# A change to a kernel

A Trainium2 kernel in raw Bass. Each change is traced through the code before it is run; then its result is given, and at the end why.

## The inputs

From the reference program:

~~~python
kernel_name = 'mk_prb_d1_jaxref_r8_0b5f7f'
~~~

The reference program's inputs, by name, type and shape:

~~~text
L0_attn_x: float32 [16, 256, 128]
L0_attn_Wqkv: float32 [128, 384]
L0_attn_bqkv: float32 [384]
L0_attn_Wout: float32 [128, 128]
L0_attn_bout: float32 [128]
L0_attn_omega: float32 [2, 16, 8, 32]
L0_attn_quad_nodes: float32 [2]
L0_attn_quad_weights: float32 [2]
L0_ffn_gamma_x: float32 [128]
L0_ffn_gamma_slot: float32 [128]
L0_ffn_slot_embeds: float32 [8, 64, 128]
L0_ffn_w1: float32 [128, 512]
L0_ffn_w2: float32 [512, 128]
~~~

## The kernel

This version passes the check below. Parts that the changes do not touch are left out, as marked.

~~~python
from contextlib import ExitStack
import concourse.bass as bass
from concourse import mybir
F32 = mybir.dt.float32
F32R = mybir.dt.float32r
F16 = mybir.dt.float16
BF16 = mybir.dt.bfloat16
ALU = mybir.AluOpType
ACT = mybir.ActivationFunctionType
AX_X = mybir.AxisListType.X
B, T, C = 16, 256, 128
HEADS, HD = 16, 8
R, M = 2, 32
GROUPS = HEADS // 4
QUADS = 4
TILES = T // 128
SLOTS = 512
NCH = SLOTS // 128
HID = 512
MCH = HID // 128
# ... lines 21 to 30 left out
def count(b, per, extra):
    i, u = b
    if isinstance(i, int):
        return (2 * i + u) * per + extra
    return i * (2 * per) + (u * per + extra)
# ... lines 36 to 38 left out
def after(eng, sem, value):
    if isinstance(value, int) and value <= 0:
        return
    eng.wait_ge(sem, value)
# ... lines 43 to 64 left out
def build(nc, x, Wqkv, bqkv, Wout, bout, omega, nodes, weights, gamma_x, gamma_slot, slot_embeds,
          w1, w2, out):
    with ExitStack() as ctx:
# ... lines 68 to 80 left out
        w1_hi = sb("w1_hi", [128, HID], F32R)
        w1_lo = sb("w1_lo", [128, HID], F32R)
        w2_sb = sb("w2_sb", [128, MCH, 128])
# ... lines 84 to 89 left out
        se_rows = sb("se_rows", [128, NCH, 128])
        se_n = sb("se_n", [128, NCH, 128])
# ... lines 92 to 113 left out
        junk = sb("junk", [128, NCH, C])
# ... lines 115 to 126 left out
        ctx_sb = sb("ctx_sb", [128, 2, T])
# ... lines 128 to 134 left out
        comb_t = sb("comb_t", [128, NCH, T])
        slot_rs = sb("slot_rs", [128, 2, 2])
        slot_v = sb("slot_v", [128, NCH, 128])
        slot_hi = sb("slot_hi", [128, SLOTS], F32R)
        slot_lo = sb("slot_lo", [128, SLOTS], F32R)
        hid_t = sb("hid_t", [128, MCH, SLOTS])
        proc = sb("proc", [128, NCH, 129])
# ... lines 142 to 146 left out
        x01 = pb("x01", [128, 2, 512])
        x23 = pb("x23", [128, 2, 512])
# ... lines 149 to 218 left out
        cx_ok = sem("cx_ok")
        cs_ok = sem("cs_ok")
        ct_ok = sem("ct_ok")
# ... lines 222 to 240 left out
        sll_ok = sem("sll_ok")
        hd_ok = sem("hd_ok")
        ge_ok = sem("ge_ok")
# ... lines 244 to 254 left out
        def home(b, g):
            if is_row(b, B - 1):
                return (x01, p_s)[g][:, :, 384:512]
            if g == 1 and is_row(b, B - 2):
                return x23[:, 1, 0:256].rearrange("p (j t) -> p j t", j=TILES)
            if g == 1:
                return x01[:, 1, 0:256].rearrange("p (j t) -> p j t", j=TILES)
            return p_s[:, :, 384:512]
        def heads_out(b):
            return p_t if is_row(b, B - 1) else x23
# ... lines 265 to 290 left out
        def _(sp):
# ... lines 292 to 316 left out
            def spread(dst, src, n):
                return sp.dma_start(dst[:, :], src.rearrange("(a n) -> a n", a=1).broadcast_to([dst.shape[0], n]))
# ... lines 319 to 323 left out
            for dst, src in ((gx_col, gamma_x), (gs_col, gamma_slot)):
                sp.dma_start(dst[:, :], src.rearrange("(a n) -> a n", n=1)).then_inc(d_gs, 16)
# ... lines 326 to 330 left out
            sp.dma_start(w2_sb[:, :, :], w2.rearrange("(c p) d -> p c d", p=128)).then_inc(d_late, 16)
# ... lines 332 to 342 left out
            def row(b, first, nxt, nxt2):
                if nxt2:
# ... lines 345 to 358 left out
        def _(pool):
# ... lines 360 to 363 left out
            for dst, src, got in ((weight_c, weights, d_wt), (node_c, nodes, d_col)):
                for h in range(2):
                    pool.dma_start(dst[64 * h:64 * h + 64, :],
# ... lines 367 to 394 left out
            def place_v(b):
                hold(pool, qkvs_ok, count(b, 1, 1))
                hold(pool, cx_ok, count(b, 4, -4))
# ... lines 398 to 421 left out
            pool.tensor_tensor(w1_lo[:, :], w1_f[:, :], w1_hi[:, :].bitcast(F32), ALU.subtract).then_inc(w1_split, 1)
            def first_row():
                b, b1 = (0, 0), (0, 1)
                residual(b1)
                squares(pool, b1)
                mask_b(b, 0)
                mask_b(b, 1)
                place_v(b1)
                mask_b(b, 2)
                mask_b(b, 3)
                qk_apply(pool, b1)
                hold(pool, qkn_ok, count(b1, 1, 1))
                hold(pool, d_st, count(b1, 16, 0))
                pool.tensor_copy(stacked(2), parted()).then_inc(stcp_ok, 1)
                stack_low(pool, b1)
                mask_b(b, 4)
                mask_b(b, 5)
            def row(b, first, nxt, nxt2):
                b1, bp = step(b, 1), step(b, -1)
# ... lines 441 to 443 left out
                mask_pair(bp, 6)
                mask_pair(bp, 7)
                if nxt:
                    residual(b1)
                    squares(pool, b1)
                mask_b(b, 0)
                mask_b(b, 1)
                if nxt:
                    qk_apply(pool, b1)
                    stack_low(pool, b1)
                mask_b(b, 2)
                mask_b(b, 3)
                if nxt:
                    place_v(b1)
# ... lines 458 to 465 left out
        def _(act):
# ... lines 467 to 473 left out
            def xt_high(b):
                after(act, tr_ok, count(b, 1, 1))
                src = x23 if is_row(b, 1) else x01
# ... lines 477 to 484 left out
            def feature_exp(b, g):
                after(act, cl_ok, count(b, 4, g + 1))
                after(act, sb_ok, count(b, 8, 2 * g - 2))
                k = 2 * g % 4
                nc.scalar.activation(feat[:, k:k + 2, :], arg[:, k:k + 2, :], ACT.Exp,
                                     bias=f_bias[:, 0:1]).then_inc(fe_ok, 1)
            def evac_b(b, p):
                after(act, sb_ok, count(b, 8, p + 1))
                after(act, cx_ok, count(b, 4, p // 2 - 3))
                nc.scalar.activation(s_sb[:, p, 1, :], (p_s, p_t)[p % 2][:, 1, 0:384], ACT.Copy).then_inc(eb_ok, 1)
            def evac_pair(b, p):
                after(act, sa_ok, count(b, 8, p + 1))
                after(act, sb_ok, count(b, 8, p + 1))
                after(act, cx_ok, count(b, 4, p // 2 - 3))
                nc.scalar.activation(s_sb[:, p, :, :], (p_s, p_t)[p % 2][:, :, 0:384], ACT.Copy).then_inc(ev_ok, 1)
            def ctx_copy(b, g):
                after(act, cx_ok, count(b, 4, 2 * g + 2))
                after(act, ct_ok, count(b, 1, 0))
                nc.scalar.activation(ctx_sb[:, g, :].rearrange("p (j t) -> p j t", j=TILES), home(b, g),
                                     ACT.Copy).then_inc(cs_ok, 1)
            def attn_copy(b):
                after(act, ab_ok, count(b, 1, 1))
                after(act, wo_ok, count(b, 1, 0))
                nc.scalar.activation(attn_t[:, :], heads_out(b)[:, 1, 0:T], ACT.Copy).then_inc(as_ok, 1)
            def dispatch_exp(b):
                for j in range(TILES):
                    after(act, shd_ok, count(b, 2, j + 1))
                    nc.scalar.activation(disp[:, j, :], x01[:, j, :], ACT.Exp).then_inc(ed_ok, 1)
            def combine_exp(b):
                after(act, shc_ok, count(b, 1, 1))
                nc.scalar.activation(comb_t[:, :, :], x23[:, :, :], ACT.Exp).then_inc(ec_ok, 1)
# ... lines 516 to 525 stand in the diff
                                     x01[:, h, 0:256].rearrange("p (c d) -> p c d", d=C), ACT.Copy).then_inc(prs_ok, 1)
            def spread(dst, src, n):
                return act.dma_start(dst[:, :], src.rearrange("(a n) -> a n", a=1).broadcast_to([dst.shape[0], n]))
            first = x[0:T, :].rearrange("(a p) c -> p a c", p=64)
            act.dma_start(xin[64:128, 0, :, :], first[:, 1:3, :]).then_inc(d_x[0], 16)
            spread(node_b, nodes, R).then_inc(d_feat, 16)
            act.dma_start(wqkv_f[:, :], Wqkv).then_inc(d_qkv, 16)
            spread(bqkv_bc, bqkv, 3 * C).then_inc(d_rows, 16)
            b0, b1 = (0, 0), (0, 1)
            nc.scalar.preload_act_table_set(LN_EXP)
            ln_root(b0)
            for h in range(2):
                act.wait_ge(d_se[h], 16)
                for c in (2 * h, 2 * h + 1):
                    last = nc.scalar.activation(junk[:, c, :], se_rows[:, c, :], ACT.Square,
                                                accum_out=small[:, CS, c:c + 1])
                if h == 0:
                    xt_high(b0)
            last.then_inc(se_ss, 1)
            act.wait_ge(se_cl, 1)
            nc.scalar.activation(small[:, CT_, 4:8], small[:, CT_, 0:4], ACT.Ln).then_inc(se_a, 1)
            act.wait_ge(se_a, 1)
# ... lines 548 to 554 left out
            nc.scalar.activation(se_hi[:, :], x01[:, 1, :], ACT.Copy, scale=g_col[:, 0:1]).then_inc(se_h, 1)
            nc.scalar.preload_act_table_set(LN_EXP)
            qk_root(b0)
# ... lines 558 to 563 left out
            last.then_inc(om_s, 1)
            stack_high(b0)
            nc.scalar.activation(stacked(2), parted(), ACT.Copy).then_inc(stcp_ok, 1)
            act.wait_ge(om_s, 1)
            for r in range(R):
                last = nc.scalar.activation(omega_part(omega_f, r), omega_part(omega_f, r), ACT.Copy,
                                            scale=om_scale[:, r:r + 1])
            last.then_inc(om_s, 1)
            act.wait_ge(d_w1, 16)
            nc.scalar.activation(w1_hi[:, :], w1_f[:, :], ACT.Copy, scale=gx_col[:, 0:1]).then_inc(w1_s, 1)
            act.wait_ge(w1_s, 1)
            nc.scalar.activation(w1_f[:, :], w1_f[:, :], ACT.Copy, scale=gx_col[:, 0:1]).then_inc(w1_s, 1)
            def first_row():
                b, b2 = b0, step(b0, 2)
                dispatch_exp(b)
                ln_root(b1)
                combine_exp(b)
                xt_high(b1)
                slots_high(b)
                act.wait_ge(f_ok, 1)
                feature_exp(b, 0)
                feature_exp(b, 1)
# ... lines 586 to 595 stand in the diff
                proc_copy(b, 0)
                proc_copy(b, 1)
                feature_exp(b, 2)
                xt_high(b2)
                stack_high(b1)
                feature_exp(b, 3)
                evac_b(b, 4)
                evac_b(b, 5)
            def row(b, first, nxt, nxt2):
                if first:
                    first_row()
                    return
# ... lines 608 to 636 stand in the diff
                if nxt:
                    proc_copy(b, 0)
                    proc_copy(b, 1)
                    attn_copy(bp)
                feature_exp(b, 2)
                feature_exp(b, 3)
                if not nxt:
                    proc_copy(b, 0)
                    proc_copy(b, 1)
                if nxt2:
                    xt_high(b2)
                evac_b(b, 4)
                evac_b(b, 5)
                if not nxt:
                    attn_copy(bp)
            run_rows(act, row)
            last_row = (B // 2 - 1, 1)
            act.wait_ge(sb_ok, 8 * B - 1)
            nc.scalar.activation(s_sb[:, 6, 1, :], p_s[:, 1, 0:384], ACT.Copy).then_inc(te_ok, 1)
            ctx_copy(last_row, 0)
            ctx_copy(last_row, 1)
            attn_copy(last_row)
            act.wait_ge(o2_ok, B)
            v = out[(B - 1) * T:B * T, :].rearrange("(a p) c -> p a c", p=64)
            act.dma_start(v[:, 1:3, :], out_sb[64:128, 1, :, :]).then_inc(d_out[1], 16)
        @block.vector
        def _(dve):
            def newton(src, y, t, w, done, base, extra):
                ys, ts = small[:, y, 0:w], small[:, t, 0:w]
                nc.vector.scalar_tensor_tensor(ts, ys, -0.5, ys, ALU.mult, ALU.mult).then_inc(done, 1)
                after(dve, done, count(base, 3, extra - 2))
                nc.vector.tensor_tensor(ts, ts, small[:, src, 0:w], ALU.mult).then_inc(done, 1)
# ... lines 669 to 679 stand in the diff
                last.then_inc(ln_s, 1)
                after(dve, ln_s, count(b, 3, 2))
                nc.vector.tensor_scalar(small[:, VE, 0:2], mv[:, :, 1], LN_EPS, None, ALU.add)
                nc.vector.tensor_scalar(small[:, VE, 2:4], mv[:, :, 1], VAR_FLOOR, None, ALU.max).then_inc(ln_s, 1)
            def ln_newton(b):
                after(dve, ln_a, count(b, 2, 2))
                after(dve, ln_s, count(b, 3, 3))
                newton(VE, VY, VT, 4, ln_n, b, 3)
            def ln_scale(b):
                after(dve, sl_ok, count(b, 2, -2))
                for j in range(TILES):
                    last = nc.vector.tensor_scalar(xg[:, b[1], j, 0:C], xin[:, b[1], j, :], mv[:, j, 0:1],
                                                   small[:, VT, 2 + j:3 + j], ALU.subtract, ALU.mult)
                last.then_inc(xg_ok, 1)
                for j in range(TILES):
                    last = nc.vector.tensor_scalar(small[:, SG, j:j + 1], small[:, VT, j:j + 1],
                                                   small[:, VE, 2 + j:3 + j], small[:, VT, 2 + j:3 + j],
                                                   ALU.mult, ALU.mult)
                last.then_inc(sg_ok, 1)
            def xt_low(b):
                after(dve, xth_ok, count(b, 1, 1))
                src = x23 if is_row(b, 1) else x01
                nc.vector.tensor_tensor(xt_lo[:, b[1], :], src[:, 0, 0:T], xt_hi[:, b[1], :].bitcast(F32),
                                        ALU.subtract).then_inc(xtl_ok, 1)
            def qkv_bias(b):
# ... lines 705 to 707 left out
                for j in range(TILES):
                    after(dve, qkv_ok, count(b, 2, j + 1))
                    last = nc.vector.scalar_tensor_tensor(qkv[:, j, :], x23[:, j, 0:384], small[:, SG, j:j + 1],
                                                          bqkv_bc[:, :], ALU.mult, ALU.add)
                last.then_inc(qkvs_ok, 1)
            def qk_norms(b):
                after(dve, sq_ok, count(b, 1, 1))
                nc.vector.tensor_reduce(small[:, NQ, :], qk_sq[:, :, :].rearrange("p j (h d) -> p (j h) d", d=HD),
                                        AX_X, ALU.add).then_inc(red_ok, 1)
                after(dve, red_ok, count(b, 2, 1))
                nc.vector.tensor_scalar(small[:, NM, :], small[:, NQ, :], NORM_FLOOR, None,
                                        ALU.max).then_inc(red_ok, 1)
            def qk_newton(b):
                after(dve, qk_a, count(b, 2, 2))
                after(dve, red_ok, count(b, 2, 2))
                newton(NM, NY, NT, 64, qk_nw, b, 3)
            def clip(b, g):
                after(dve, ft_ok, count(b, 4, g + 1))
                after(dve, fg_ok, count(b, 4, g + 1))
                after(dve, fe_ok, count(b, 4, g - 1))
                k = 2 * g % 4
                nc.vector.tensor_scalar(arg[:, k:k + 2, :], (p_s, p_t)[g % 2][:, :, :], f_low[:, 0:1], f_high[:, 0:1],
                                        ALU.max, ALU.min).then_inc(cl_ok, 1)
            def evac_a(b, p):
                after(dve, sa_ok, count(b, 8, p + 1))
# ... lines 733 to 738 stand in the diff
                for j in range(TILES):
                    last = nc.vector.tensor_scalar(
                        den[:, j, :].rearrange("p (g k q) -> p g q k", g=2, q=QUADS),
                        t[:, :, j, :, HD:HD + 10:9], DEN_FLOOR, None, ALU.max)
                last.then_inc(dn_ok, 1)
                after(dve, dn_ok, count(b, 1, 1))
                nc.vector.reciprocal(rden[:, :, :], den[:, :, :]).then_inc(rd_ok, 1)
                after(dve, rd_ok, count(b, 1, 1))
                after(dve, ab_ok, count(b, 1, 0))
                for a in range(4):
                    rows = t[:, a // 2, :, :, v_col(a):v_col(a) + HD]
                    rn = rden[:, :, QUADS * a:QUADS * a + QUADS].rearrange("p j (q d) -> p j q d", d=1).broadcast_to(
                        [128, TILES, QUADS, HD])
                    last = nc.vector.tensor_tensor(
                        attn[:, :, 32 * a:32 * a + 32].rearrange("p j (q d) -> p j q d", d=HD), rows, rn, ALU.mult)
                last.then_inc(at_ok, 1)
            def token_maximum(b, j):
                after(dve, lt_ok, count(b, 2, 0))
                after(dve, lg_ok, count(b, 2, j + 1))
                nc.vector.tensor_scalar(log_sb[:, j, :], x01[:, j, :], 1.0, LOWEST, ALU.mult, ALU.max,
                                        accum_out=maxima[:, 4 + j:5 + j]).then_inc(lc_ok, 1)
            def slot_maxima(b):
                for h in range(2):
                    after(dve, lt_ok, count(b, 2, h + 1))
                    nc.vector.tensor_reduce(maxima[:, 2 * h:2 * h + 2], x23[:, h, :].rearrange("p (c t) -> p c t", t=T),
                                            AX_X, ALU.max).then_inc(mx_ok, 1)
            def slots_norm(b, half):
                after(dve, sl_ok, count(b, 2, half + 1))
                v = x01[:, half, 0:258].rearrange("p (c d) -> p c d", d=129)
                nc.vector.reciprocal(slot_rs[:, half, :], v[:, :, C]).then_inc(slr_ok, 1)
                after(dve, slr_ok, count(b, 2, half + 1))
                rs = slot_rs[:, half, :].rearrange("p (c d) -> p c d", d=1).broadcast_to([128, 2, C])
                nc.vector.tensor_tensor(slot_v[:, 2 * half:2 * half + 2, :], v[:, :, 0:C], rs,
                                        ALU.mult).then_inc(slv_ok, 1)
            def slots_low(b):
                after(dve, slh_ok, count(b, 1, 1))
                nc.vector.tensor_tensor(slot_lo[:, :], x01[:, 0, :], slot_hi[:, :].bitcast(F32),
                                        ALU.subtract).then_inc(sll_ok, 1)
            def add_experts(b):
                after(dve, fi_ok, count(b, 1, 1))
                v = x23[:, 0, 0:258].rearrange("p (j d) -> p j d", d=129)
                nc.vector.reciprocal(comb_rs[:, :], v[:, :, C]).then_inc(rf_ok, 1)
                after(dve, rf_ok, count(b, 1, 1))
                after(dve, xr_ok, count(b, 1, 1))
                for j in range(TILES):
                    last = nc.vector.scalar_tensor_tensor(ffn_res[:, b[1], j, :], v[:, j, 0:C], comb_rs[:, j:j + 1],
                                                          xres[:, b[1], j, :], ALU.mult, ALU.add)
                last.then_inc(o1_ok, 1)
            def add_attention(b):
                after(dve, wo_ok, count(b, 1, 1))
                after(dve, o1_ok, count(b, 1, 1))
                after(dve, d_out[b[1]], landed(b, 0))
                nc.vector.tensor_tensor(out_sb[:, b[1], :, :],
                                        heads_out(b)[:, 1, 256:512].rearrange("p (j c) -> p j c", j=2), ffn_res[:, b[1], :, :],
                                        ALU.add).then_inc(o2_ok, 1)
            b0, b1 = (0, 0), (0, 1)
# ... lines 795 to 800 stand in the diff
            dve.wait_ge(d_qkv, 16)
            nc.vector.tensor_copy(wqkv_hi[:, :], wqkv_f[:, :]).then_inc(wq_split, 1)
            dve.wait_ge(wq_split, 1)
            nc.vector.tensor_tensor(wqkv_lo[:, :], wqkv_f[:, :], wqkv_hi[:, :].bitcast(F32),
                                    ALU.subtract).then_inc(wq_split, 1)
            xt_low(b0)
            dve.wait_ge(se_ss, 1)
            nc.vector.tensor_scalar(small[:, CT_, 0:4], small[:, CS, 0:4], NORM_FLOOR, None, ALU.max).then_inc(se_cl, 1)
            dve.wait_ge(se_a, 2)
            ys, ts = small[:, CT_, 8:12], small[:, CT_, 12:16]
            nc.vector.scalar_tensor_tensor(ts, ys, -0.5, ys, ALU.mult, ALU.mult).then_inc(se_nw, 1)
            dve.wait_ge(se_nw, 1)
            nc.vector.tensor_tensor(ts, ts, small[:, CT_, 0:4], ALU.mult).then_inc(se_nw, 1)
            dve.wait_ge(se_nw, 2)
            nc.vector.scalar_tensor_tensor(ts, ts, 1.5, ys, ALU.add, ALU.mult).then_inc(se_nw, 1)
            dve.wait_ge(d_feat, 16)
            dve.wait_ge(d_wt, 32)
            nc.vector.tensor_scalar(node_b2[:, :], node_b[:, :], 0.0, 2.0, ALU.max, ALU.mult)
            nc.vector.tensor_scalar(weight_pos[:, :], weight_c[:, :], 0.0, 1.0 / M, ALU.max, ALU.mult).then_inc(f_in, 1)
            dve.wait_ge(se_nw, 3)
            nc.vector.tensor_tensor(se_n[:, :, :], se_rows[:, :, :],
                                    small[:, CT_, 12:16].rearrange("p (c a) -> p c a", a=1).broadcast_to([128, NCH, C]),
                                    ALU.mult).then_inc(se_ok, 1)
            dve.wait_ge(d_gs, 32)
            nc.vector.scalar_tensor_tensor(g_col[:, :], gs_col[:, :], float(C) ** 0.5, gx_col[:, :], ALU.mult,
                                           ALU.mult).then_inc(gs_s, 1)
            dve.wait_ge(d_rows, 16)
            qkv_bias(b0)
            squares(dve, b0)
            qk_norms(b0)
            dve.wait_ge(f_root, 1)
            nc.vector.tensor_scalar(coef_pos[:, :], coef[:, :], 1e-30, None, ALU.max).then_inc(f_pos, 1)
            dve.wait_ge(se_h, 1)
            nc.vector.scalar_tensor_tensor(se_lo[:, :], x01[:, 1, :], g_col[:, 0:1], se_hi[:, :].bitcast(F32),
                                           ALU.mult, ALU.subtract).then_inc(se_l, 1)
            qk_newton(b0)
            qk_apply(dve, b0)
            def first_row():
                b, b2 = b0, step(b0, 2)
                token_maximum(b, 0)
# ... lines 841 to 846 stand in the diff
                nc.vector.tensor_scalar(f_high[:, :], node_c[:, :], CLIP, None, ALU.add)
                dve.wait_ge(f_ln, 1)
                nc.vector.tensor_tensor(f_bias[:, :], coef_ln[:, :], node_c[:, :], ALU.subtract).then_inc(f_ok, 1)
                ln_newton(b1)
                ln_scale(b1)
                slots_norm(b, 0)
                xt_low(b1)
                slots_norm(b, 1)
                clip(b, 0)
                slots_low(b)
                clip(b, 1)
                qkv_bias(b1)
# ... lines 859 to 864 stand in the diff
                clip(b, 2)
                ln_newton(b2)
                ln_scale(b2)
                qk_newton(b1)
                clip(b, 3)
                xt_low(b2)
                add_experts(b)
                evac_a(b, 4)
                evac_a(b, 5)
            def row(b, first, nxt, nxt2):
                if first:
                    first_row()
                    return
                b1, b2, bp = step(b, 1), step(b, 2), step(b, -1)
                for j in range(TILES):
# ... lines 880 to 891 stand in the diff
                slots_low(b)
                if nxt:
                    qk_norms(b1)
                evac_a(b, 2)
                evac_a(b, 3)
                if nxt:
                    qk_newton(b1)
                if nxt2:
                    ln_newton(b2)
                if nxt2:
                    ln_scale(b2)
                clip(b, 2)
                if nxt:
                    ctx_norm(bp)
                clip(b, 3)
                if nxt:
                    add_experts(b)
                else:
                    ctx_norm(bp)
                if nxt2:
                    xt_low(b2)
                if nxt:
                    add_attention(bp)
# ... lines 915 to 927 left out
        def _(pe):
            def three(dst, a_hi, a_lo, w_hi, w_lo, start, stop):
                for i, (a, w) in enumerate(((a_hi, w_hi), (a_hi, w_lo), (a_lo, w_hi))):
                    mm = nc.tensor.matmul(dst, a, w, start=start and i == 0, stop=stop and i == 2,
                                          skip_group_check=True)
                return mm
            def transposes(b):
# ... lines 935 to 938 left out
                dst = x23 if is_row(b, 1) else x01
                for j in range(TILES):
                    mm = nc.tensor.transpose(dst[:, 0, 128 * j:128 * j + 128], xg[:, b[1], j, 0:C], ident[:, :])
                mm.then_inc(tr_ok, 1)
            def qkv_product(b):
# ... lines 944 to 946 left out
                for j in range(TILES):
                    sl = slice(128 * j, 128 * j + 128)
                    three(x23[:, j, 0:384], xt_hi[:, b[1], sl], xt_lo[:, b[1], sl], wqkv_hi[:, :], wqkv_lo[:, :],
                          True, True).then_inc(qkv_ok, 1)
            def project(b, g):
                after(pe, d_st, count(b, 16, 16))
                if g == 0:
                    hold(pe, ev_ok, count(b, 2, -1))
                    hold(pe, cs_ok, count(b, 2, -1))
# ... lines 956 to 965 left out
            def scores(b, p):
# ... lines 967 to 972 left out
                dst = (p_s, p_t)[p % 2]
                for keys, rows, lo, hi, o in BLOCKS:
                    for u, done in enumerate((sa_ok, sb_ok)):
                        f = feat[64 * u:64 * u + 64, p % 4, :]
                        mm = nc.tensor.matmul(dst[rows:rows + 64, u, o:o + hi - lo], f[:, T + keys:T + keys + 64],
                                              f[:, lo:hi], start=True, stop=True, skip_group_check=True)
                        if keys == 192:
                            mm.then_inc(done, 1)
            def context(b, a):
                dst = home(b, a // 2)
                one_bank = a // 2 == 1 and not is_row(b, B - 1)
                for kt, j in ((0, 0), (0, 1), (1, 1)):
                    for q in range(QUADS):
                        p = 2 * a + q // 2
                        o = 128 * (kt + j)
                        mm = nc.tensor.matmul(dst[32 * q:32 * q + 32, j, :], vw[:, b[1], kt, QUADS * a + q, :],
                                              s_sb[:, p, q % 2, o:o + 128],
                                              start=(kt == 0 and a % 2 == 0 and not (one_bank and j == 1)),
                                              stop=(kt == j and a % 2 == 1), skip_group_check=True)
                mm.then_inc(cx_ok, 1)
# ... lines 993 to 996 left out
                if last:
                    pe.wait_ge(prs_ok, 2 * B)
                else:
                    after(pe, ev_ok, count(b, 2, 1))
                context(b, 0)
                context(b, 1)
            def lump_high(b, last):
                after(pe, ea_ok, count(b, 6, 6))
                if last:
                    pe.wait_ge(tl_ok, 3)
                    pe.wait_ge(mb_ok, 8 * B - 1)
                else:
                    after(pe, mb_ok, count(b, 8, 8))
                    if is_row(b, B - 2):
                        pe.wait_ge(ec_ok, B)
                    else:
                        after(pe, slv_ok, count(b, 2, 4))
                context(b, 2)
                context(b, 3)
            def ctx_transposed(b):
                after(pe, cs_ok, count(b, 2, 2))
# ... lines 1018 to 1024 stand in the diff
                        mm = nc.tensor.transpose(heads_out(b)[:, 0, o:o + 128], ctx_sb[:, g, 128 * j:128 * j + 128], ident[:, :])
                mm.then_inc(ct_ok, 1)
            def attn_back(b):
                after(pe, at_ok, count(b, 1, 1))
                for j in range(TILES):
                    mm = nc.tensor.transpose(heads_out(b)[:, 1, 128 * j:128 * j + 128], attn[:, j, :], ident[:, :])
                mm.then_inc(ab_ok, 1)
            def attention_out(b):
                after(pe, as_ok, count(b, 1, 1))
                for j in range(TILES):
                    mm = nc.tensor.matmul(heads_out(b)[:, 1, 256 + 128 * j:384 + 128 * j], attn_t[:, 128 * j:128 * j + 128],
                                          wout_sb[:, :], start=True, stop=True, skip_group_check=True)
                mm.then_inc(wo_ok, 1)
            def logits_tokens(b, nxt):
                if nxt and not is_row(b, 0):
                    after(pe, xth_ok, count(b, 1, 2))
                    after(pe, xtl_ok, count(b, 1, 2))
                else:
                    after(pe, xth_ok, count(b, 1, 1))
                    after(pe, xtl_ok, count(b, 1, 1))
                after(pe, prs_ok, count(b, 2, 0))
                hi, lo = xt_hi[:, b[1], :], xt_lo[:, b[1], :]
                for j in range(TILES):
                    sl = slice(128 * j, 128 * j + 128)
                    three(x01[:, j, :], hi[:, sl], lo[:, sl], se_hi[:, :], se_lo[:, :], True, False).then_inc(lg_ok, 1)
            def logits_turned(b):
                after(pe, lc_ok, count(b, 2, 2))
                for c in range(NCH):
                    if c % 2 == 0:
                        after(pe, (o1_ok, o2_ok)[c // 2], count(b, 1, -(c // 2)))
                    for j in range(TILES):
                        o = T * (c % 2) + 128 * j
                        mm = nc.tensor.matmul(x23[:, c // 2, o:o + 128], log_sb[:, j, 128 * c:128 * c + 128],
                                              ident[:, :], start=(j == 0 and c % 2 == 0), stop=False,
                                              is_transpose=True, skip_group_check=True)
                    if c % 2 == 1:
                        mm.then_inc(lt_ok, 1)
            def shift(b):
                after(pe, mx_ok, count(b, 2, 2))
                for j in range(TILES):
                    for c in range(NCH):
                        mm = nc.tensor.matmul(x01[:, j, 128 * c:128 * c + 128],
                                              maxima[:, c:c + 1].broadcast_to([128, 128]), neg_ident[:, :],
                                              start=False, stop=True, skip_group_check=True)
                    mm.then_inc(shd_ok, 1)
                ni = neg_ident[:, :].rearrange("p (a t) -> p a t", a=1).broadcast_to([128, 2, 128])
                for h in range(2):
                    for j in range(TILES):
                        v = x23[:, h, :].rearrange("p (c t) -> p c t", c=2)[:, :, 128 * j:128 * j + 128]
                        mm = nc.tensor.matmul(v, maxima[:, 4 + j:5 + j].broadcast_to([128, 128]), ni,
                                              start=False, stop=True, skip_group_check=True)
                mm.then_inc(shc_ok, 1)
            def slot_sums(b, half):
                after(pe, ed_ok, count(b, 2, 2))
                for c in (2 * half, 2 * half + 1):
                    for j in range(TILES):
                        mm = nc.tensor.matmul(x01[:, half, 129 * (c % 2):129 * (c % 2) + 129],
                                              disp[:, j, 128 * c:128 * c + 128], xg[:, b[1], j, :],
                                              start=(j == 0), stop=(j == TILES - 1), skip_group_check=True)
                mm.then_inc(sl_ok, 1)
            def slots_transposed(b):
                after(pe, slv_ok, count(b, 2, 2))
                for c in range(NCH):
                    mm = nc.tensor.transpose(x01[:, 0, 128 * c:128 * c + 128], slot_v[:, c, :], ident[:, :])
# ... lines 1089 to 1118 stand in the diff
                        mm = nc.tensor.matmul(x01[:, c // 2, o:o + 128], hid_t[:, m, 128 * c:128 * c + 128],
                                              w2_sb[:, m, :], start=False, stop=(m == 3), skip_group_check=True)
                    if c % 2 == 1:
                        mm.then_inc(pr_ok, 1)
            def combine(b, chunks):
                after(pe, ec_ok, count(b, 1, 1))
                after(pe, at_ok, count(b, 1, 0))
                for c in chunks:
                    if c % 2 == 0:
                        after(pe, prs_ok, count(b, 2, c // 2 + 1))
                    for j in range(TILES):
                        mm = nc.tensor.matmul(x23[:, 0, 129 * j:129 * j + 129], comb_t[:, c, 128 * j:128 * j + 128],
                                              proc[:, c, :], start=(c == 0 and j == 0), stop=(c == NCH - 1),
                                              skip_group_check=True)
                if c == NCH - 1:
                    mm.then_inc(fi_ok, 1)
            def zeros(n):
                for u in range(n):
                    nc.tensor.matmul(p_s[:, u % 2, 0:384], ident[:, :], s_sb[:, 0, 0, :], start=True, stop=True)
            b0, b1 = (0, 0), (0, 1)
            pe.wait_ge(pool_id, 2)
            pe.wait_ge(s_zero, 1)
            zeros(5)
            transposes(b0)
            pe.wait_ge(wq_split, 2)
            qkv_product(b0)
            pe.wait_ge(se_ok, 1)
            for c in range(NCH):
                mm = nc.tensor.transpose(x01[:, 1, 128 * c:128 * c + 128], se_n[:, c, :], ident[:, :])
            mm.then_inc(se_t, 1)
# ... lines 1149 to 1151 left out
            def first_row():
                b, b2 = b0, step(b0, 2)
                pe.wait_ge(se_h, 1)
                pe.wait_ge(se_l, 1)
                logits_tokens(b, True)
                zeros(3)
                logits_turned(b)
                zeros(1)
                shift(b)
                slot_sums(b, 0)
                transposes(b1)
                slot_sums(b, 1)
                pe.wait_ge(d_dup, 64)
                pe.wait_ge(om_s, 3)
                project(b, 0)
                project(b, 1)
                slots_transposed(b)
                qkv_product(b1)
                pe.wait_ge(w1_split, 1)
                pe.wait_ge(w1_s, 1)
                pe.wait_ge(d_late, 16 * LATE)
                hidden(b, True, True, 0)
                scores(b, 0)
                scores(b, 1)
# ... lines 1176 to 1185 stand in the diff
                scores(b, 4)
                scores(b, 5)
            def row(b, first, nxt, nxt2):
                if first:
                    first_row()
                    return
                b1, b2, bp = step(b, 1), step(b, 2), step(b, -1)
                logits_tokens(b, nxt)
                scores(bp, 6)
                scores(bp, 7)
                logits_turned(b)
                lump_low(bp, False)
                shift(b)
                project(b, 0)
                project(b, 1)
                slot_sums(b, 0)
                slot_sums(b, 1)
                if nxt:
# ... lines 1204 to 1221 stand in the diff
                    attn_back(bp)
                    combine(b, (0, 1, 2, 3))
                    attention_out(bp)
                    if nxt2:
                        transposes(b2)
                scores(b, 4)
                scores(b, 5)
                if not nxt:
                    attn_back(bp)
            run_rows(pe, row)
            last_row = (B // 2 - 1, 1)
            scores(last_row, 6)
            scores(last_row, 7)
            attention_out((B // 2 - 1, 0))
            lump_low(last_row, True)
            lump_high(last_row, True)
            combine(last_row, (0,))
            ctx_transposed(last_row)
            combine(last_row, (1, 2, 3))
            attn_back(last_row)
            attention_out(last_row)
_INS = ['L0_attn_x', 'L0_attn_Wqkv', 'L0_attn_bqkv', 'L0_attn_Wout', 'L0_attn_bout', 'L0_attn_omega',
# ... lines 1244 to 1263 left out
~~~

## The check

Each version is built for the chip and then run in the instruction-level simulator with its race detector on. The run must end, and the outputs must be finite and agree with the reference within bounds. A version can fail by a data race, a semaphore race, a deadlock, NaN or inf, wrong values, a read of memory that it has not written, or a refusal by the build. The simulator fills memory that was never written with NaN and refuses most reads of bytes that still belong to an earlier tile.

## Change 1, to the kernel above

~~~diff
--- before.py
+++ after.py
@@ -516,10 +516,13 @@
             def slots_high(b):
                 after(act, slt_ok, count(b, 1, 1))
                 nc.scalar.activation(slot_hi[:, :], x01[:, 0, :], ACT.Copy).then_inc(slh_ok, 1)
-            def gelu(b, half):
-                after(act, hd_ok, count(b, 2, half + 1))
-                nc.scalar.activation(hid_t[:, 2 * half:2 * half + 2, :], (x01, x23)[half][:, :, :],
-                                     ACT.Gelu).then_inc(ge_ok, 1)
+            def gelu_low(b):
+                after(act, hd_ok, count(b, 2, 1))
+                for m in (1, 0):
+                    nc.scalar.activation(hid_t[:, m, :], x01[:, m, :], ACT.Gelu).then_inc(ge_ok, 1)
+            def gelu_high(b):
+                after(act, hd_ok, count(b, 2, 2))
+                nc.scalar.activation(hid_t[:, 2:4, :], x23[:, :, :], ACT.Gelu).then_inc(ge_ok, 1)
             def proc_copy(b, h):
                 after(act, pr_ok, count(b, 2, h + 1))
                 nc.scalar.activation(proc[:, 2 * h:2 * h + 2, 0:C],
@@ -586,10 +589,10 @@
                 evac_b(b, 0)
                 evac_b(b, 1)
                 nc.scalar.preload_act_table_set(GELU)
-                gelu(b, 0)
+                gelu_low(b)
                 evac_b(b, 2)
                 evac_b(b, 3)
-                gelu(b, 1)
+                gelu_high(b)
                 nc.scalar.preload_act_table_set(LN_EXP)
                 qk_root(b1)
                 ln_root(b2)
@@ -608,29 +611,32 @@
                 b1, b2, bp = step(b, 1), step(b, 2), step(b, -1)
                 evac_pair(bp, 6)
                 evac_pair(bp, 7)
-                ctx_copy(bp, 0)
                 dispatch_exp(b)
                 combine_exp(b)
                 feature_exp(b, 0)
                 if nxt2:
                     ln_root(b2)
-                if not nxt:
+                if nxt:
+                    slots_high(b)
+                    evac_b(b, 0)
+                    feature_exp(b, 1)
+                    evac_b(b, 1)
                     ctx_copy(bp, 1)
-                slots_high(b)
-                evac_b(b, 0)
-                feature_exp(b, 1)
-                evac_b(b, 1)
-                if nxt:
+                else:
+                    feature_exp(b, 1)
                     ctx_copy(bp, 1)
+                    evac_b(b, 0)
+                    evac_b(b, 1)
+                    slots_high(b)
                 evac_b(b, 2)
                 if nxt:
                     qk_root(b1)
                 evac_b(b, 3)
                 nc.scalar.preload_act_table_set(GELU)
-                gelu(b, 0)
+                gelu_low(b)
                 if nxt:
                     stack_high(b1)
-                gelu(b, 1)
+                gelu_high(b)
                 if nxt:
                     nc.scalar.activation(stacked(2), parted(), ACT.Copy).then_inc(stcp_ok, 1)
                 nc.scalar.preload_act_table_set(LN_EXP)
@@ -669,11 +675,12 @@
                 after(dve, done, count(base, 3, extra - 1))
                 nc.vector.scalar_tensor_tensor(ts, ts, 1.5, ys, ALU.add, ALU.mult).then_inc(done, 1)
                 after(dve, done, count(base, 3, extra))
-            def ln_stats(b):
+            def ln_gather(b):
                 after(dve, d_x[b[1]], landed(b, 1))
                 for j in range(TILES):
                     last = nc.vector.bn_stats(bn6[:, j, :], xin[:, b[1], j, :])
                 last.then_inc(ln_s, 1)
+            def ln_stats(b):
                 hold(dve, ln_s, count(b, 3, 1))
                 for j in range(TILES):
                     last = nc.vector.bn_aggr(mv[:, j, :], bn6[:, j, :])
@@ -733,6 +740,11 @@
                 after(dve, cx_ok, count(b, 4, p // 2 - 3))
                 nc.vector.tensor_tensor(s_sb[:, p, 0, :], (p_s, p_t)[p % 2][:, 0, 0:384], causal[:, :],
                                         ALU.mult).then_inc(ea_ok, 1)
+            def low_copy(b):
+                after(dve, cx_ok, count(b, 4, 2))
+                after(dve, ct_ok, count(b, 1, 0))
+                nc.vector.tensor_copy(ctx_sb[:, 0, :].rearrange("p (j t) -> p j t", j=TILES),
+                                      home(b, 0)).then_inc(cs_ok, 1)
             def ctx_norm(b):
                 after(dve, ct_ok, count(b, 1, 1))
                 t = heads_out(b)[:, 0, :].rearrange("p (g j q r) -> p g j q r", g=2, j=TILES, q=QUADS)
@@ -795,6 +807,7 @@
             nc.vector.memset(s_sb[:, 0, 0, :], 0.0).then_inc(s_zero, 1)
             nc.vector.memset(omega_f[:, :, :], 0.0).then_inc(om_zero, 1)
             nc.vector.memset(vw[:, :, :, :, :], 0.0).then_inc(vz_const, 1)
+            ln_gather(b0)
             ln_stats(b0)
             ln_newton(b0)
             ln_scale(b0)
@@ -841,6 +854,7 @@
                 stack_low(dve, b0)
                 token_maximum(b, 1)
                 slot_maxima(b)
+                ln_gather(b1)
                 ln_stats(b1)
                 dve.wait_ge(d_col, 32)
                 nc.vector.tensor_scalar(f_low[:, :], node_c[:, :], -CLIP, None, ALU.add)
@@ -859,6 +873,7 @@
                 evac_a(b, 0)
                 evac_a(b, 1)
                 qk_norms(b1)
+                ln_gather(b2)
                 ln_stats(b2)
                 evac_a(b, 2)
                 evac_a(b, 3)
@@ -880,12 +895,17 @@
                     token_maximum(b, j)
                 slot_maxima(b)
                 if nxt2:
+                    ln_gather(b2)
+                low_copy(bp)
+                if nxt2:
                     ln_stats(b2)
                 clip(b, 0)
+                if not nxt:
+                    clip(b, 1)
                 slots_norm(b, 0)
                 slots_norm(b, 1)
-                clip(b, 1)
-                if nxt:
+                if nxt:
+                    clip(b, 1)
                     qkv_bias(b1)
                 evac_a(b, 0)
                 evac_a(b, 1)
@@ -1018,7 +1038,7 @@
                 if is_row(b, B - 1):
                     pe.wait_ge(tl_ok, 3)
                 else:
-                    after(pe, ge_ok, count(b, 2, 4))
+                    after(pe, ge_ok, count(b, 3, 6))
                 for g in range(2):
                     for j in range(TILES):
                         o = 256 * g + 128 * j
@@ -1089,30 +1109,35 @@
                 mm.then_inc(slt_ok, 1)
             def hidden(b, first, nxt, half):
                 if half == 0:
-                    after(pe, sll_ok, count(b, 1, 1))
                     after(pe, slh_ok, count(b, 1, 1))
                 elif nxt:
                     after(pe, qkvs_ok, count(b, 1, 2))
                 else:
                     after(pe, ec_ok, count(b, 1, 1))
                     after(pe, cs_ok, count(b, 2, 0))
-                for m in (2 * half, 2 * half + 1):
+                for m in ((1, 0), (2, 3))[half]:
                     if m == 1 and not first:
                         after(pe, cs_ok, count(b, 2, 0))
                     sl = slice(128 * m, 128 * m + 128)
-                    mm = three((x01, x23)[half][:, m % 2, :], w1_hi[:, sl], w1_lo[:, sl], slot_hi[:, :],
-                               slot_lo[:, :], True, True)
+                    dst = (x01, x23)[half][:, m % 2, :]
+                    nc.tensor.matmul(dst, w1_hi[:, sl], slot_hi[:, :], start=True, stop=False, skip_group_check=True)
+                    nc.tensor.matmul(dst, w1_lo[:, sl], slot_hi[:, :], start=False, stop=False, skip_group_check=True)
+                    if m == 1:
+                        after(pe, sll_ok, count(b, 1, 1))
+                    mm = nc.tensor.matmul(dst, w1_hi[:, sl], slot_lo[:, :], start=False, stop=True,
+                                          skip_group_check=True)
                 mm.then_inc(hd_ok, 1)
             def processed_low(b, parts):
-                after(pe, ge_ok, count(b, 2, 1))
                 for m in parts:
-                    for c in range(NCH):
+                    for c in (2, 3, 0, 1):
+                        if c % 2 == 0:
+                            after(pe, ge_ok, count(b, 3, 1 if m == 1 and c == 2 else 2))
                         o = 128 * (c % 2)
                         nc.tensor.matmul(x01[:, c // 2, o:o + 128], hid_t[:, m, 128 * c:128 * c + 128],
-                                         w2_sb[:, m, :], start=(m == 0 and c % 2 == 0), stop=False,
+                                         w2_sb[:, m, :], start=(m == 1 and c % 2 == 0), stop=False,
                                          skip_group_check=True)
             def processed_high(b):
-                after(pe, ge_ok, count(b, 2, 2))
+                after(pe, ge_ok, count(b, 3, 3))
                 for c in range(NCH):
                     o = 128 * (c % 2)
                     for m in (2, 3):
@@ -1176,10 +1201,10 @@
                 hidden(b, True, True, 1)
                 scores(b, 2)
                 scores(b, 3)
-                processed_low(b, (0,))
+                processed_low(b, (1,))
                 project(b, 2)
                 project(b, 3)
-                processed_low(b, (1,))
+                processed_low(b, (0,))
                 processed_high(b)
                 combine(b, (0, 1, 2, 3))
                 transposes(b2)
@@ -1204,18 +1229,21 @@
                     qkv_product(b1)
                 else:
                     lump_high(bp, False)
-                slots_transposed(b)
+                if nxt:
+                    slots_transposed(b)
                 scores(b, 0)
                 scores(b, 1)
                 if nxt:
                     lump_high(bp, False)
+                else:
+                    slots_transposed(b)
                 scores(b, 2)
                 scores(b, 3)
                 hidden(b, first, nxt, 0)
                 hidden(b, first, nxt, 1)
                 project(b, 2)
                 project(b, 3)
-                processed_low(b, (0, 1))
+                processed_low(b, (1, 0))
                 ctx_transposed(bp)
                 processed_high(b)
                 if nxt:
~~~

### Trace

1. Hunks in order. Row r has bp = r-1 and b2 = r+2.
 - `gelu` splits into `gelu_low` (m=1, then m=0) and `gelu_high`. `ge_ok` goes from 2 to 3 per row.
 - first_row on ACT uses the new calls.
 - row on ACT drops `ctx_copy(bp, 0)`, and the last row's order becomes feature_exp 1, ctx_copy(bp,1), evac_b 0/1, slots_high.
 - `ln_stats` splits into `ln_gather` (bn6) and `ln_stats`.
 - DVE gains `low_copy`, which reads p_s[:, :, 384:512], writes ctx_sb[:, 0] and increments `cs_ok`.
 - Calls to ln_gather are added. In the last row clip 1 comes before slots_norm.
 - `ctx_transposed` waits `ge_ok` count(b,3,6).
 - `hidden` takes m as (1,0), puts the slot_lo product third and moves the `sll_ok` wait.
 - `processed_low` takes chunks (2,3,0,1) and starts at m=1. `processed_high` waits for 3.
 - PE in the last row moves slots_transposed behind scores 0/1.

2. `ge_ok` arithmetic. Row 0 gives m=1 at 1, m=0 at 2, high at 3. Row 7 gives 22, 23, 24 and row 15 gives 46, 47, 48. `processed_low` waits 3r+1 for m=1, c=2 and 3r+2 otherwise; `processed_high` waits 3r+3. `ctx_transposed(bp)` waits 3(r-1)+6 = 3r+3, which is the high gelu of row r. That gelu reads x23 before the transposes write x23 bank 0. ACT alone increments `ge_ok`, in order. Every printed wait on it has been rescaled.

3. Does the early start of processed m=1 collide with the gelu still running? At 3r+1 the PE writes only c=2 and c=3, i.e. x01[:, 1], while ACT reads x01[:, 0] for m=0. The Trainium skill's PSUM page makes a collision a matter of bank × quadrant, and these are two banks. Bank 0 is first written at c=0, behind `ge_ok` 3r+2. hid_t[:, 1] is complete at 3r+1 and hid_t[:, 0] at 3r+2, before its first use.

4. Start flags. With m=1, c=2 clears bank 1 and writes 0:128. c=3 has start=False and falls on cleared bits at 128:256, so it overwrites. c=0 and c=1 do the same in bank 0. Then m=0 adds to all four, and m=2,3 add in `processed_high`. In first_row the parts are (1,) and then (0,), with only project 2/3 between them, which write p_s/p_t. Had m=0 stayed first, the start would have wiped its sums; the parts tuples are `(1, 0)` and `(1,)`, `(0,)`, so that does not happen.

5. `hidden`, half 0. The first write now goes to x01[:, 1]. Its earlier contents are slot sums half 1, read by slots_norm and closed by `slv_ok` 2r+2 in slots_transposed, and in middle rows home(bp,1), closed by `after(pe, cs_ok, count(b, 2, 0))`, still executed before the first m=1 matmul. The first two products need slot_hi only, behind `slh_ok`. DVE slots_low may be reading x01[:, 0] meanwhile, which is another bank. The third product waits `sll_ok` r+1 before reading slot_lo. m=0 then overwrites bank 0 after both readers have finished. Half 1 follows on the PE queue, so slot_lo is also ready for it. The three products match the old three, with only the order changed; w1_lo is behind `w1_split`. `hd_ok` fires after m=0, so both banks are complete.

6. hid_t reuse: the gelu of row r waits `hd_ok`, posted by PE after row r-1's processed matmuls. The skill says matmuls complete in program order. The reversed m order does not weaken this.

7. `low_copy(bp)` data. It waits cx_ok 4(r-1)+2, so contexts 0 and 1 are complete (row 1: 2; row 8: 30; row 15: 58). home(bp,0) is p_s[:, :, 384:512], including for B-2. Who else touches p_s then? evac_pair(bp,6) on ACT was finished before context 0, through `ev_ok` 2(r-1)+1. evac_pair(bp,7) reads p_t. PE project(b,0) holds on `cs_ok` 2r-1. ctx_sb[:, 0] was last read by ctx_transposed(bp-1), closed by `ct_ok` r-1. A DVE copy from PSUM to fp32 SBUF is legal.

8. `cs_ok` now has two incrementing engines. Can ACT's ctx_copy(bp,1) satisfy 2r-1 before low_copy? ACT runs feature_exp(b,0) first. That waits cl_ok 4r+1, which DVE posts in clip(b,0), placed after low_copy and waiting on `project(b, 0)` output. The PE side also holds on 2r-1 before lump_high produces cx_ok 4r. Hence 2r-1 always comes from DVE and 2r from ACT. In the other direction, low_copy(bp) waits `ct_ok` r-1, posted after cs_ok 2r-2. In the tail ACT makes both copies of row 15, after its own value 30. The order is total. The body of `hold` is left out, but the cl_ok path alone orders the two increments.

9. Waits removed with ACT's ctx_copy(bp,0): cx_ok and ct_ok. The next ACT work, dispatch_exp, waits `shd_ok`, posted by PE after lump_low. feature_exp waits cl_ok and sb_ok, and evac_b waits cx_ok itself. None of these leaned on the removed copy.

10. DVE liveness. low_copy follows slot_maxima, so shift can proceed; lump_low needs evacuations from the previous row, ACT's evac_pair(bp,6), and lc_ok, all earlier. ln_gather(b2) before it waits for the x load of b2, whose buffer was last used for row b in earlier rows (residual(b), ln_scale(b)). The SP loop is left out; printed lines show no dependence on low_copy. The split keeps `ln_s` at gather 1, then aggr 2, then 3, and every printed ln_stats call has its gather in front.

11. Last row, r=15. DVE: clip 0, clip 1 (needs project 1 and fe_ok 60), slots_norm 0/1, evac_a 0/1, slots_low. PE: slot_sums, lump_high(14) into x23 bank 1 after ec_ok 16, scores 0/1, slots_transposed, scores 2/3, hidden. ACT: feature_exp 1, ctx_copy(14,1) on cx_ok 60, evac_b 0/1, slots_high on slt_ok. Every wait points to something earlier in this interleaving. scores(15,1) needs clip 1, now early. scores(15,2) needs evac 0, which precedes slots_high on ACT, while on DVE evac_a 0/1 precede slots_low. No cycle. x23 bank 1 is overwritten by hidden half 1 only after cs_ok 30.

12. Weighing. No fault was found. The riskiest new access is low_copy's read of p_s and its increment of the shared `cs_ok`, closed by cx_ok 4(r-1)+2 and by feature_exp's cl_ok wait in front of ctx_copy(bp,1). Remaining doubt sits in left-out lines. The forecast is that the run ends with correct values.

Verdict before the run: it passes the check (chance of passing: 88 in 100).

### Result

The version passed the check. It also gave the right result on a Trainium2 chip.

## Why change 1 passed

A near version failed with a data race:

~~~text
PsumBankConflict: PSUM bank conflict (core 0): PE WRITE(x01) and the earlier Activation READ(x01) both use PSUM bank 4, partitions 0-31, and nothing orders them: the earlier instruction is Activation instruction #40 and engine PE is only synchronized with Activation instructions through #39.
Prior Instruction I-730 : ACT Activation out=[dt.float32@hid_t_set:[[2048, 128], [1, 512]]] in=[dt.float32@x01_set:[[1024, 128], [1, 512]], 0, 1, 0] func=ActivationFunctionType.Gelu  update:S[ge_ok]++1
[cut]
~~~

From that version to this one:

~~~diff
--- before.py
+++ after.py
@@ -1130,6 +1130,7 @@
             def processed_low(b, parts):
                 for m in parts:
-                    after(pe, ge_ok, count(b, 3, 2 - m))
-                    for c in range(NCH):
+                    for c in (2, 3, 0, 1):
+                        if c % 2 == 0:
+                            after(pe, ge_ok, count(b, 3, 1 if m == 1 and c == 2 else 2))
                         o = 128 * (c % 2)
                         nc.tensor.matmul(x01[:, c // 2, o:o + 128], hid_t[:, m, 128 * c:128 * c + 128],
~~~

The place most likely to break is the first product of `processed_low`. `gelu_low` now posts `ge_ok` twice: 3r+1 after reading `x01[:, 1, :]` for m=1, and 3r+2 after reading `x01[:, 0, :]` for m=0. The PE may start on the first value, but its destination is `x01[:, c // 2, ...]`, so chunks 0 and 1 land in the bank that the m=0 gelu may still be reading.

The order `for c in (2, 3, 0, 1)` with `1 if m == 1 and c == 2 else 2` keeps this right. Chunks 2 and 3 go to `x01[:, 1]`, already read, and the wait for 3r+2 stands before chunk 0.

The near version waited `count(b, 3, 2 - m)`, which is 3r+1 for m=1, and then ran `range(NCH)` from chunk 0. Its message says so: a PE write to x01 against an Activation Gelu read of `x01_set`, with PE synchronized only through #39 while the read is #40. Each Gelu there posts `ge_ok`. That #39 is the m=1 gelu and #40 the m=0 one is likely; the message prints neither m.

The rule is in the message and in the PSUM page of the Trainium skill: two engines that use one bank × quadrant must be ordered, because accesses that meet there at the same time raise a hardware error. The near version's chip behaviour is not run.

The trace in hindsight. Step 3 decided it: at 3r+1 only chunks 2 and 3 are written, and bank 0 is "first written at c=0, behind `ge_ok` 3r+2". That is exactly the pair the near version left unordered. Step 2's counts recompute: 1, 2, 3 for row 0; 22, 23, 24 for row 7; 46, 47, 48 for row 15. Step 4's start flags also hold, since `start=(m == 1 and c % 2 == 0)` agrees with the new order of parts.

Step 12 ranked another access as the riskiest, though the near failure sits at step 3. Step 8 left the body of `hold` open and step 10 the SP loop; the pass shows no fault there in the simulator.

To carry over. When one activation over two PSUM banks is split into two with a count each, check for every early wait that the matmuls behind it write only banks whose reader has already posted, chunk by chunk in issue order.
